# A change to a kernel

A Trainium2 kernel in raw Bass. Each change is traced through the code before it is run; then its result is given, and at the end why.

## The inputs

From the reference program:

~~~python
kernel_name = 'mk_adj_preln_d1_adj_r2_024428'
_drawn_inputs = setup_inputs
def setup_inputs(seed: int=0):
    np.random.seed(seed)
    _w = jnp.asarray
    def _rec_inputs():
        import jax
        import jax.numpy as jnp
        _gk = jax.random.key(seed)
        x = -0.0002928 + 1 * jax.random.normal(jax.random.fold_in(_gk, 1), (8, 1024, 256), jnp.float32)
        _a = jax.random.bernoulli(jax.random.fold_in(_gk, 2), 0.015625, (8, 1024, 1024))
        _a = jnp.logical_or(_a, jnp.swapaxes(_a, -1, -2))
        _a = jnp.logical_or(_a, jnp.eye(1024, dtype=bool))
        adj = _a.astype(jnp.int32)
        return (x, adj)
    x, adj = _rec_inputs()
    def _L0_gnn_setup():
        import jax, jax.numpy as jnp
        import numpy as np
        L = 3
        D = 256
        B, N = (8, 512)
        EPS = 1e-05
        def layernorm(x, gamma, beta):
            mu = jnp.mean(x, axis=-1, keepdims=True)
            var = jnp.var(x, axis=-1, keepdims=True)
            return (x - mu) * jax.lax.rsqrt(var + EPS) * gamma + beta
        key = jax.random.key(seed)
        ks = jax.random.split(key, 12)
        s = 1.0 / np.sqrt(D)
        node_features = jax.random.normal(ks[0], (B, N, D), dtype=jnp.float32)
        adjacency_matrix = jax.random.randint(ks[1], (B, N, N), 0, 2, dtype=jnp.int32)
        return {'node_features': node_features, 'adjacency_matrix': adjacency_matrix, 'attn_w': jax.random.normal(ks[2], (L, 2 * D), dtype=jnp.float32) * (1.0 / np.sqrt(2 * D)), 'attn_b': jax.random.normal(ks[3], (L,), dtype=jnp.float32) * 0.01, 'W1': jax.random.normal(ks[4], (L, D, 4 * D), dtype=jnp.float32) * s, 'b1': jnp.zeros((L, 4 * D), dtype=jnp.float32), 'W2': jax.random.normal(ks[5], (L, 4 * D, D), dtype=jnp.float32) * (1.0 / np.sqrt(4 * D)), 'b2': jnp.zeros((L, D), dtype=jnp.float32), 'g1': jnp.ones((L, D), dtype=jnp.float32), 'beta1': jnp.zeros((L, D), dtype=jnp.float32), 'g2': jnp.ones((L, D), dtype=jnp.float32), 'beta2': jnp.zeros((L, D), dtype=jnp.float32)}
    _L0_gnn_all = _L0_gnn_setup()
    _L0_gnn_in = {k: v for k, v in _L0_gnn_all.items() if k in ('attn_w', 'attn_b', 'W1', 'b1', 'W2', 'b2', 'g1', 'beta1', 'g2', 'beta2')}
    del _L0_gnn_all
    return {'x': x, 'adj': adj, 'L0_gnn_attn_w': _L0_gnn_in['attn_w'], 'L0_gnn_attn_b': _L0_gnn_in['attn_b'], 'L0_gnn_W1': _L0_gnn_in['W1'], 'L0_gnn_b1': _L0_gnn_in['b1'], 'L0_gnn_W2': _L0_gnn_in['W2'], 'L0_gnn_b2': _L0_gnn_in['b2'], 'L0_gnn_g1': _L0_gnn_in['g1'], 'L0_gnn_beta1': _L0_gnn_in['beta1'], 'L0_gnn_g2': _L0_gnn_in['g2'], 'L0_gnn_beta2': _L0_gnn_in['beta2']}
def setup_inputs(seed=0):
    import zlib
    import numpy as np
    out = dict(_drawn_inputs(seed))
    spreads = {'L0_gnn_b1': (0.0, 0.1),
     'L0_gnn_b2': (0.0, 0.1),
     'L0_gnn_g1': (1.0, 0.2),
     'L0_gnn_beta1': (0.0, 0.1),
     'L0_gnn_g2': (1.0, 0.2),
     'L0_gnn_beta2': (0.0, 0.1)}
    factors = {'L0_gnn_attn_b': 192.224}
    for name, (base, spread) in spreads.items():
        noise = np.random.default_rng([zlib.crc32(name.encode()), seed]).standard_normal(out[name].shape)
        drawn = base * np.exp(spread * noise) if base else spread * noise
        out[name] = jnp.asarray(drawn.astype(out[name].dtype))
    for name, factor in factors.items():
        out[name] = (out[name] * factor).astype(out[name].dtype)
    return out
~~~

## The kernel

This version passes the check below. Parts that the changes do not touch are left out, as marked.

~~~python
import concourse.bass as bass
from concourse import mybir
from contextlib import ExitStack
def gnn_kernel(nc, x, adj, attn_w, attn_b, W1, b1, W2, b2, g1, beta1, g2, beta2, out):
    f32, f16, bf16 = mybir.dt.float32, mybir.dt.float16, mybir.dt.bfloat16
    i32, u8 = mybir.dt.int32, mybir.dt.uint8
    ALU, ACT, AX = mybir.AluOpType, mybir.ActivationFunctionType, mybir.AxisListType
    RMAX = bass.bass_isa.ReduceOp.max
    B, N, D = x.shape
    L, F = b1.shape
    P = 128
    NT, DT, FT = N // P, D // P, F // P
    NC, CT = 2, NT // 2
    CN = CT * P
    PAIRS = B // 2
    EPS, SLOPE = 1e-5, 0.2
# ... lines 17 to 26 left out
    with ctx:
        def sb(name, shape, dt):
            return ctx.enter_context(nc.sbuf_tensor(name, shape, dt))
        def sem(name):
            return ctx.enter_context(nc.semaphore(name))
        X = [sb(f"X{s}", [P, NT, D], f32) for s in range(2)]
# ... lines 33 to 37 left out
        PL = sb("PL", [P, NT, N], f16)
        HTH = sb("HTH", [P, DT, CN], f16)
        HTL = sb("HTL", [P, DT, CN], f16)
        GR = 4
# ... lines 42 to 49 stand in the diff
        G1, BB, G2, BE2, WI, WJ = range(6)
        B1 = sb("B1", [P, L * FT], f32)
        GB1 = sb("GB1", [P, 2, L * DT], f32)
        AB = sb("AB", [P, L], f32)
        AB2 = sb("AB2", [P, 1], f32)
        XN = ADJ[:, :, :].bitcast(f32).rearrange("p a n -> p (a n)").rearrange("p (t d) -> p t d", d=D)
        IDF = sb("IDF", [P, P], f32)
        IDB = sb("IDB", [P, P], bf16)
        KP = 3 * 2 * NT
# ... lines 59 to 65 stand in the diff
        SJS = [sb(f"SJS{s}", [P, NT], f32) for s in range(2)]
        MX = sb("MX", [P, NT], f32)
# ... lines 68 to 81 left out
        RSB = sb("RSB", [P, NT], f32)
        NMR = sb("NMR", [P, NT], f32)
        NMB = sb("NMB", [P, NT], f32)
# ... lines 85 to 87 left out
        K = 10 + DT
        AW1, AW2, AH, AG, AXN, AXE, D1, D2, AB_, ABN, GS = range(11)
        LC = sb("LC", [P, L * K], f32)
        VC = sb("VC", [P, K], f32)
        SC = sb("SC", [P, K], f32)
        SB1 = sb("SB1", [P, FT], f32)
        VW = sb("VW", [P, 2, D], f32)
        AX0 = sb("AX0", [P, 1], f32)
        INV = sb("INV", [P, 5], f32)
        R = ctx.enter_context(nc.psum_tensor("R", [P, 4 * 512], f32))
        FB = [ctx.enter_context(nc.psum_tensor(f"FB{i}", [P, 512], f32)) for i in range(2)]
        AC = [ctx.enter_context(nc.psum_tensor(f"AC{i}", [P, 512], f32)) for i in range(2)]
        RU, RV = R[:, 0:N], R[:, N:2 * N]
        RT = R[:, N:N + P // 2].bitcast(bf16)
        RM = [R[:, 512 * i:512 * i + 512].bitcast(bf16) for i in range(4)]
        const_in, const_ready = sem("const_in"), sem("const_ready")
        raw_in, maxes_ready, maxed, halves_ready, halves_out = (
            sem(n) for n in ("raw_in", "maxes_ready", "maxed", "halves_ready", "halves_out"))
        w1_in, w2_in = sem("w1_in"), sem("w2_in")
        x_in = [sem(f"x_in{s}") for s in range(2)]
        adj_in = [sem(f"adj_in{i}") for i in range(2)]
        adj_used, bias_ready, mask_turned, mask_ready = (
            sem(n) for n in ("adj_used", "bias_ready", "mask_turned", "mask_ready"))
        batch_var, batch_rstd, batch_norm = sem("batch_var"), sem("batch_rstd"), sem("batch_norm")
        batch_relu, xn_in, beta_done = sem("batch_relu"), sem("xn_in"), sem("beta_done")
        batch_scored, sp_steps = sem("batch_scored"), sem("sp_steps")
        xo_in, xo_sum, out_done = sem("xo_in"), sem("xo_sum"), sem("out_done")
        acc_full, acc_free = sem("acc_full"), sem("acc_free")
        f_full, f_free = sem("f_full"), sem("f_free")
        var_ready, rstd_ready = sem("var_ready"), sem("rstd_ready")
        nmr_ready, n_ready, r_ready, scored = (
            sem(k) for k in ("nmr_ready", "n_ready", "r_ready", "scored"))
        ht_hi = sem("ht_hi")
        g_hi, ff2_done = sem("g_hi"), sem("ff2_done")
# ... lines 122 to 134 stand in the diff
                eng.wait_ge(s, v)
        def row(k, l):
            return ROWS[:, k, bass.ds(l * D, D)]
# ... lines 138 to 144 left out
        def _(sp):
            for k, t in ((G1, g1), (BB, beta1), (G2, g2), (BE2, beta2)):
                sp.dma_start(ROWS[:, k, :], t.rearrange("l d -> (l d)").partition_broadcast(P)).then_inc(const_in, 16)
            sp.dma_start(VWB[:, :], b2.rearrange("l d -> (l d)").partition_broadcast(P)).then_inc(const_in, 16)
            for k, c in ((WI, 0), (WJ, D)):
                sp.dma_start(ROWS[:, k, :].rearrange("p (l d) -> p l d", l=L),
                             attn_w[:, c:c + D].partition_broadcast(P)).then_inc(const_in, 16)
# ... lines 152 to 163 left out
            for l in range(L):
                need(sp, halves_ready, l)
                sp.dma_start(E[:, 0:2, :], W1_v[l]).then_inc(raw_in, 16)
                sp.dma_start(E[:, 2:4, :].rearrange("p a (c d) -> p (a c) d", d=D), W2_v[l]).then_inc(raw_in, 16)
                if l == 0:
                    for s in range(2):
                        sp.dma_start(X[s][:, :, :], x_v[s]).then_inc(x_in[s], 16)
# ... lines 171 to 173 left out
            sp.wait_ge(halves_ready, L)
            sp.dma_start(halves_dram[L - 1], (PH if L % 2 else PL)[:, :, :]).then_inc(halves_out, 16)
            sp.wait_ge(halves_out, 16 * L)
            for s in range(2):
                load_adj(s, s)
            def body(p, l, it, last):
# ... lines 180 to 183 left out
                if last:
                    nxt = (p + 1) % PAIRS
                    for s in range(2):
# ... lines 187 to 192 left out
                        for c in range(NC):
                            ts = slice(CT * c, CT * c + CT)
                            done = 2 * (2 * p + s) + c
# ... lines 196 to 203 left out
        def _(pool):
            n = [0]
            def link(ins):
                n[0] += 1
                ins.then_inc(g_chain, 1)
                pool.wait_ge(g_chain, n[0])
# ... lines 210 to 218 left out
            for s in range(2):
                pool.memset(XH[s][:, :, D:D + 1], 1.0).then_inc(const_ready, 1)
# ... lines 221 to 225 left out
            def rstd(mv, rs, c, ready, n_ready, done):
                pool.wait_ge(ready, n_ready)
                link(pool.tensor_tensor(VE[:, :], mv[:, CT * c:CT * c + CT, 1], EPSC[:, :], ALU.add))
                pool.tensor_tensor(rs[:, CT * c:CT * c + CT], VE[:, :], NHALF[:, :], ALU.pow).then_inc(done, 1)
                pool.wait_ge(done, n_ready)
# ... lines 231 to 239 left out
            def p_lower(k, j):
                pool.wait_ge(p_hi, NT * k + j + 1)
                pool.tensor_tensor(PL[:, j, :], E[:, j % ER, :], PH[:, j, :], ALU.subtract).then_inc(p_lo, 1)
            for j in range(NT):
                p_lower(0, j)
            def body(p, l, it, last):
                pool.sem_clear(g_chain)
                n[0] = 0
                for s in range(2):
                    U = 2 * it + s
                    def affine(c, ready, n_ready, g, b, done):
                        xs = X[s][:, CT * c:CT * c + CT, :]
                        pool.wait_ge(ready, n_ready)
                        pool.sem_inc(g_chain, 1)
                        n[0] += 1
                        link(pool.tensor_tensor(xs, xs, spread_row(g, l), ALU.mult))
                        ins = pool.tensor_tensor(xs, xs, spread_row(b, l), ALU.add)
                        if done is None:
                            link(ins)
                        else:
                            ins.then_inc(done, 1)
                    def finished(c):
                        rstd(MV, RS, c, var_ready, 4 * U + 3 + c, rstd_ready)
                        affine(c, scored, 2 * U + c + 1, G2, BE2, x_final if c == NC - 1 and not last else None)
                        if last:
                            done = 2 * (2 * p + s) + c
                            pool.wait_ge(xo_in, 16 * done + 16)
                            pool.tensor_tensor(XO[:, :, :], XO[:, :, :], X[s][:, CT * c:CT * c + CT, :],
# ... lines 268 to 277 stand in the diff
                    for j in range(4, 8):
                        p_lower(U + 1, j)
# ... lines 280 to 282 left out
        def _(act):
            n = [0]
            def link(ins):
                n[0] += 1
                ins.then_inc(a_chain, 1)
                act.wait_ge(a_chain, n[0])
            PCOL = AB2[:, 0:1]
            def x_upper(s, k, ax):
                act.wait_ge(x_final, k + 1)
                act.activation(XH[s][:, :, D:D + 1], ax.unsqueeze(1).to_broadcast([P, NT, 1]), ACT.Copy)
                act.activation(XH[s][:, :, 0:D], X[s][:, :, :], ACT.Copy, scale=ax).then_inc(x_hi, 1)
            def batch_rows(v, rows):
                for c in range(NC):
                    act.wait_ge(batch_norm, NC * v + c + 1)
                    for t in range(CT * c, CT * c + CT):
                        ins = act.activation(rows[:, t, :], rows[:, t, :], ACT.Relu,
                                             bias=NMB[:, t:t + 1], scale=RSB[:, t:t + 1])
                    ins.then_inc(batch_relu, 1)
            def batch_mask(s, v):
# ... lines 302 to 320 stand in the diff
                batch_rows(v, X[v])
                act.wait_ge(batch_relu, NC * v + NC)
                act.sem_inc(x_final, 1)
            act.wait_ge(batch_relu, NC * 2)
# ... lines 325 to 332 stand in the diff
                act.sem_clear(a_chain)
                n[0] = 0
                act.wait_ge(ff2_done, 2 * FF_N * it + GR)
                act.activation(SB1[:, :], B1[:, bass.ds(l * FT, FT)], ACT.Copy)
                link(act.activation(SC[:, :], LC[:, bass.ds(l * K, K)], ACT.Copy))
                for s in range(2):
                    U, o = 2 * it + s, 1 - s
                    def normed(c):
                        act.wait_ge(nmr_ready, 2 * U + c + 1)
                        for t in range(CT * c, CT * c + CT):
# ... lines 343 to 381 stand in the diff
                        batch_mask(s, 2 * p + s + 2)
                        act.wait_ge(xo_sum, 2 * (2 * p + s) + 2)
                        act.wait_ge(batch_relu, NC * (2 * p + s + 3))
                        act.activation(X[s][:, :, :], XN, ACT.Copy).then_inc(x_final, 1)
            steps(act, body)
        @block.tensor
        def _(pe):
# ... lines 389 to 395 stand in the diff
                pe.wait_ge(turned_ready, 2 * k + half + 1)
                for q in range(2 * NT if half else NT):
                    ins = pe.matmul(R[:, q * P:(q + 1) * P], SEL[:, q, :], PT[:, :], start=True, stop=True)
                ins.then_inc(rows_ready, 1)
            def batch_mask(s, v, k):
# ... lines 401 to 407 stand in the diff
                                           IDB[:, :])
                    ins.then_inc(mask_turned, 1)
# ... lines 410 to 423 left out
            def body(p, l, it, last):
                for s in range(2):
                    U = 2 * it + s
                    def attend(t):
                        if t == 0:
                            pe.wait_ge(x_hi, U + 1)
# ... lines 430 to 437 stand in the diff
                            pe.matmul(ac[:, 0:D], ph, XL[s][:, j, :], start=False, stop=False,
                                      skip_group_check=True)
# ... lines 440 to 459 stand in the diff
                            pe.matmul(FB[f % 2][:, :], WS[:, 0, cols], hh, start=(d == 0), stop=False)
                            pe.matmul(FB[f % 2][:, :], WS[:, 0, cols], hl, start=False, stop=False)
                            ins = pe.matmul(FB[f % 2][:, :], WS[:, 1, cols], hh, start=False, stop=(d == DT - 1))
                        ins.then_inc(f_full, 1)
# ... lines 464 to 474 stand in the diff
                            gh, gl = (g[:, k % GR, t * P:(t + 1) * P] for g in (GH, GL))
                            pe.matmul(ac, gh, wh, start=(f == 0 and t % 2 == 0), stop=False,
                                      skip_group_check=not (f == 0 and t % 2 == 0))
                            pe.matmul(ac, gh, wl, start=False, stop=False, skip_group_check=True)
                            end = f == FT - 1 and t % 2 == 0
                            ins = pe.matmul(ac, gl, wh, start=False, stop=end, skip_group_check=not end)
                            if f == FT - 1 and t == 0:
# ... lines 482 to 507 stand in the diff
        @block.vector
        def _(dve):
            n = [0]
            def mark(ins):
                n[0] += 1
                ins.then_inc(v_chain, 1)
                return n[0]
            def after(m):
                dve.wait_ge(v_chain, m)
            def link(ins):
                after(mark(ins))
# ... lines 519 to 531 left out
            def row_max(s, k, t):
                link(dve.tensor_tensor_reduce(JUNKN[:, :], RU, BIAS[s][:, t, :], 1.0, OUTSIDE, ALU.add, ALU.max,
                                              MX[:, t:t + 1]))
            def row_parts(s, k, ab):
                link(dve.tensor_scalar(T1[:, :], SI[s][:, :], ab, None, ALU.add))
                link(dve.tensor_tensor(T2[:, :], T1[:, :], MX[:, :], ALU.add))
                link(dve.scalar_tensor_tensor(T2[:, :], T2[:, :], SLOPE, T2[:, :], ALU.mult, ALU.max))
# ... lines 539 to 562 stand in the diff
                                         ALU.mult, ALU.subtract).then_inc(x_lo, 1)
            def batch_bias(s, v, r):
# ... lines 565 to 567 left out
                dve.tensor_tensor(DIAG[:, :], ADJ[:, r % 2, blk], IDF[:, :], ALU.add).then_inc(adj_used, 1)
                dve.wait_ge(adj_used, NT * v + r + 1)
                dve.tensor_scalar(BIAS[s][:, r, blk], DIAG[:, :], 0.0, OUTSIDE, ALU.is_le,
                                  ALU.mult).then_inc(bias_ready, 1)
            def batch_stats(v, rows):
# ... lines 573 to 581 left out
                for c in range(NC):
                    cs = slice(CT * c, CT * c + CT)
                    dve.wait_ge(batch_rstd, NC * v + c + 1)
                    dve.scalar_tensor_tensor(NMB[:, cs], MVB[:, cs, 0], -1.0, RSB[:, cs], ALU.mult,
                                             ALU.mult).then_inc(batch_norm, 1)
            def batch_scores(s, v, rows):
                for c in range(NC):
                    dve.wait_ge(batch_relu, NC * v + c + 1)
                    node_scores(s, c, rows, batch_scored if c == NC - 1 else None)
            dve.memset(AB2[:, :], PSCALE).then_inc(v_chain, 1)
            n[0] += 1
            dve.sem_inc(acc_free, 2)
# ... lines 594 to 600 stand in the diff
            dve.wait_ge(const_in, 16 * CONSTS)
            dve.wait_ge(const_ready, 5)
            for l in range(L):
# ... lines 604 to 607 left out
                def at(k, l=l):
# ... lines 609 to 617 left out
                biggest(6, row(BE2, l)).then_inc(maxes_ready, 1)
# ... lines 619 to 650 left out
                for a, w in enumerate((w1, w2)):
                    hi, lo = (ST[:, 4 * a + 2 * h:4 * a + 2 * h + 2, :].rearrange("p a n -> p (a n)")
                              for h in range(2))
                    link(dve.tensor_scalar(hi, w, sc[:, a:a + 1], None, ALU.mult))
                    link(dve.scalar_tensor_tensor(lo, w, sc[:, a:a + 1], hi, ALU.mult, ALU.subtract))
                dve.sem_inc(halves_ready, 1)
# ... lines 657 to 663 stand in the diff
            for l in range(L):
                link(dve.tensor_copy(LC[:, K * l + AB_:K * l + AB_ + 1], AB[:, l:l + 1]))
                link(dve.tensor_copy(LC[:, K * l + ABN:K * l + ABN + 1], AB[:, (l + 1) % L:(l + 1) % L + 1]))
# ... lines 667 to 678 left out
            dve.wait_ge(rows_ready, 1)
            for t in range(NT):
                row_max(0, 0, t)
            row_parts(0, 0, AB[:, 0:1])
# ... lines 683 to 693 stand in the diff
                n[0] = 0
                dve.wait_ge(f_free, 2 * FB_N * it + 2)
                dve.tensor_copy(VC[:, :], LC[:, bass.ds(l * K, K)])
                link(dve.tensor_copy(VW[:, :, :], ROWS[:, WI:WJ + 1, bass.ds(0 if last else (l + 1) * D, D)]))
                for s in range(2):
# ... lines 699 to 707 stand in the diff
                        ins = dve.bn_aggr(MV[:, t, :], BN[:, t, :])
# ... lines 709 to 735 stand in the diff
                        dve.scalar_tensor_tensor(GL[:, g % GR, :], FB[f % 2][:, :], VC[:, AG:AG + 1],
                                                 GH[:, g % GR, :], ALU.mult, ALU.subtract).then_inc(f_free, 1)
                    def fed(c):
                        dve.wait_ge(r_ready, 2 * U + c + 1)
                        ms = []
                        for q in range(CT):
                            t = CT * c + q
                            if q == 0:
                                dve.wait_ge(acc_full, FULL_N * U + NT + c + 1)
                            if q == 2:
                                dve.wait_ge(ff2_done, FF_N * U + FT * (c + 1) + GR)
                            ins = dve.scalar_tensor_tensor(X[s][:, t, :], AC[q // 2][:, (q % 2) * D:(q % 2 + 1) * D],
# ... lines 748 to 835 stand in the diff
_INS = ['x', 'adj', 'L0_gnn_attn_w', 'L0_gnn_attn_b', 'L0_gnn_W1', 'L0_gnn_b1', 'L0_gnn_W2', 'L0_gnn_b2',
        'L0_gnn_g1', 'L0_gnn_beta1', 'L0_gnn_g2', 'L0_gnn_beta2']
# ... lines 838 to 856 left out
~~~

## The check

Each version is built for the chip and then run in the instruction-level simulator with its race detector on. The run must end, and the outputs must be finite and agree with the reference within bounds. A version can fail by a data race, a semaphore race, a deadlock, NaN or inf, wrong values, a read of memory that it has not written, or a refusal by the build. The simulator fills memory that was never written with NaN and refuses most reads of bytes that still belong to an earlier tile. The race detector takes semaphore waits and drains, with what follows from them, as order. Queue order serves between TensorE's matmuls and transposes, except in the row-tile case below; on another engine it does not order a compute instruction's write after an earlier compute instruction's read, whatever the distance. It also counts as data races, when nothing orders them, two engines on one PSUM bank and 32-partition quadrant, reads included; two matmuls from different row tiles of one tiling mode into one bank and quadrant; and two Pool instructions in which different Q7 cores both read or both write the same 16 partitions, the cores being counted from each operand's start partition. A wait on an engine's compute instruction covers its earlier compute instructions. Most reads of SBUF or PSUM bytes last written under another tensor's name are refused, padding included.

## Change 1, to the kernel above

~~~diff
--- before.py
+++ after.py
@@ -42,8 +42,9 @@
         GH = sb("GH", [P, GR, CN], f16)
         GL = sb("GL", [P, GR, CN], f16)
         WS = sb("WS", [P, 4, WN], f16)
-        ER = 4
-        E = sb("E", [P, ER + 2, N], f32)
+        ER = 5
+        E = sb("E", [P, ER, N], f32)
+        US = sb("US", [P, N], f32)
         ADJ = sb("ADJ", [P, 2, N], i32)
         XO = sb("XO", [P, CT, D], f32)
         ROWS = sb("ROWS", [P, 6, L * D], f32)
@@ -59,7 +60,7 @@
         SEL = sb("SEL", [KP, 2 * NT, P], bf16)
         NHALF = sb("NHALF", [P, CT], f32)
         JUNKN = sb("JUNKN", [P, N], bf16)
-        JUNK = JUNKN[:, 0:2 * D].bitcast(f32)
+        JUNK = [JUNKN[:, 2 * D * i:2 * D * (i + 1)].bitcast(f32) for i in range(2)]
         DIAG = sb("DIAG", [P, P], f32)
         SI = [sb(f"SI{s}", [P, NT], f32) for s in range(2)]
         SJ = [sb(f"SJ{s}", [P, NT], f32) for s in range(2)]
@@ -122,13 +123,13 @@
         x_final, x_hi, x_lo = sem("x_final"), sem("x_hi"), sem("x_lo")
         parts_ready, parts_turned, turned_ready, rows_ready = (
             sem(n) for n in ("parts_ready", "parts_turned", "turned_ready", "rows_ready"))
-        exps, e_max = sem("exps"), sem("e_max")
+        exps, e_max, u_copied = sem("exps"), sem("e_max"), sem("u_copied")
         p_f, p_hi, p_lo = sem("p_f"), sem("p_hi"), sem("p_lo")
         v_chain, a_chain, g_chain = sem("v_chain"), sem("a_chain"), sem("g_chain")
-        ACC_N, FB_N = NT + 2 * NC, NC * (DT + FT)
-        FULL_N = NT + NC
+        ACC_N, FB_N = NT - 2 + 2 * NC, 2 + NC * (DT + FT)
+        FULL_N, FF1_N = NT + NC, NC * (DT + FT)
         CONSTS = 11
-        VWB = E[:, ER, 0:L * D]
+        VWB = E[:, 4, 0:L * D]
         FF_N = NC * FT
         def need(eng, s, v):
             if not (isinstance(v, int) and v <= 0):
@@ -268,10 +269,10 @@
                                                ALU.add).then_inc(xo_sum, 1)
                     rstd(MV, RS, 0, var_ready, 4 * U + 1, rstd_ready)
                     rstd(MV, RS, 1, var_ready, 4 * U + 2, rstd_ready)
-                    affine(0, f_full, FB_N * U + DT, G1, BB, r_ready)
+                    affine(0, f_full, FF1_N * U + DT, G1, BB, r_ready)
                     for j in range(0, 4):
                         p_lower(U + 1, j)
-                    affine(1, f_full, FB_N * U + (DT + FT) + DT, G1, BB, r_ready)
+                    affine(1, f_full, FF1_N * U + (DT + FT) + DT, G1, BB, r_ready)
                     finished(0)
                     if last:
                         batch(2 * p + s + 2)
@@ -302,19 +303,16 @@
                 for j in range(NT):
                     act.wait_ge(mask_turned, NT * v + j + 1)
                     act.activation(MASK[s][:, j, :], RM[j % 4], ACT.Relu, bias=PCOL).then_inc(mask_ready, 1)
+            def copy_u(k):
+                act.wait_ge(rows_ready, 2 * k + 2)
+                need(act, e_max, NT * k)
+                act.activation(US[:, :], RU, ACT.Copy).then_inc(u_copied, 1)
             def exp_tile(s, k, j):
-                act.wait_ge(p_lo, NT * k + j + 1)
-                act.activation(E[:, j % ER, :], RU, ACT.Exp, bias=SJ[s][:, j:j + 1]).then_inc(exps, 1)
                 act.wait_ge(e_max, NT * k + j + 1)
-                act.activation(E[:, ER + j % 2, :], RV, ACT.Exp, bias=SJS[s][:, j:j + 1]).then_inc(exps, 1)
+                act.activation(E[:, j % ER, :], E[:, j % ER, :], ACT.Exp, bias=SJ[s][:, j:j + 1]).then_inc(exps, 1)
             def p_upper(k, j):
                 act.wait_ge(p_f, NT * k + j + 1)
                 act.activation(PH[:, j, :], E[:, j % ER, :], ACT.Copy).then_inc(p_hi, 1)
-            def exp_group(s, k, js):
-                if js[0] == 0:
-                    act.wait_ge(rows_ready, 2 * k + 2)
-                for j in js:
-                    exp_tile(s, k, j)
             act.wait_ge(const_in, 16 * CONSTS)
             act.wait_ge(const_ready, 5)
             for v in range(2):
@@ -325,8 +323,10 @@
             x_upper(0, 0, AX0[:, :])
             for v in range(2):
                 batch_mask(v, v)
+            copy_u(0)
             for js in (range(0, 4), range(4, 8)):
-                exp_group(0, 0, js)
+                for j in js:
+                    exp_tile(0, 0, j)
                 for j in js:
                     p_upper(0, j)
             def body(p, l, it, last):
@@ -343,39 +343,48 @@
                             ins = act.activation(X[s][:, t, :], X[s][:, t, :], ACT.Identity,
                                                  bias=NMR[:, t:t + 1], scale=RS[:, t:t + 1])
                         ins.then_inc(n_ready, 1)
-                    def ht_upper(c):
-                        for d in range(DT):
-                            act.wait_ge(f_full, FB_N * U + (DT + FT) * c + d + 1)
-                            act.activation(HTH[:, d, :], FB[d % 2][:, :], ACT.Copy,
-                                           scale=SC[:, GS + d:GS + d + 1]).then_inc(ht_hi, 1)
+                    def ht_upper(c, d):
+                        act.wait_ge(f_full, FF1_N * U + (DT + FT) * c + d + 1)
+                        act.activation(HTH[:, d, :], FB[d % 2][:, :], ACT.Copy,
+                                       scale=SC[:, GS + d:GS + d + 1]).then_inc(ht_hi, 1)
                     def gelu(c, f):
                         k = FT * c + f
-                        act.wait_ge(f_full, FB_N * U + (DT + FT) * c + DT + f + 1)
+                        act.wait_ge(f_full, FF1_N * U + (DT + FT) * c + DT + f + 1)
                         link(act.activation(FB[f % 2][:, :], FB[f % 2][:, :], ACT.Gelu,
                                             bias=SB1[:, f:f + 1], scale=SC[:, D1:D1 + 1]))
                         act.wait_ge(ff2_done, FF_N * U + k + 1)
                         act.activation(GH[:, k % GR, :], FB[f % 2][:, :], ACT.Copy,
                                        scale=SC[:, AG:AG + 1]).then_inc(g_hi, 1)
                     normed(0)
-                    ht_upper(0)
-                    normed(1)
+                    ht_upper(0, 0)
+                    ht_upper(0, 1)
                     gelu(0, 0)
                     gelu(0, 1)
-                    exp_group(o, U + 1, range(0, 4))
+                    copy_u(U + 1)
+                    for j in range(0, 4):
+                        exp_tile(o, U + 1, j)
+                    normed(1)
                     gelu(0, 2)
                     for j in range(0, 4):
                         p_upper(U + 1, j)
                         gelu(0, 3 + j)
+                    ht_upper(1, 0)
                     gelu(0, 7)
-                    x_upper(o, U + 1, SC[:, AXN:AXN + 1] if s else SC[:, AXE:AXE + 1])
-                    ht_upper(1)
+                    ht_upper(1, 1)
                     gelu(1, 0)
                     gelu(1, 1)
-                    exp_group(o, U + 1, range(4, 8))
+                    for j in range(4, 8):
+                        exp_tile(o, U + 1, j)
                     gelu(1, 2)
-                    for j in range(4, 8):
-                        p_upper(U + 1, j)
-                        gelu(1, j - 1)
+                    p_upper(U + 1, 4)
+                    gelu(1, 3)
+                    x_upper(o, U + 1, SC[:, AXN:AXN + 1] if s else SC[:, AXE:AXE + 1])
+                    gelu(1, 4)
+                    p_upper(U + 1, 5)
+                    gelu(1, 5)
+                    p_upper(U + 1, 6)
+                    gelu(1, 6)
+                    p_upper(U + 1, 7)
                     gelu(1, 7)
                     if last:
                         batch_rows(2 * p + s + 2, XN)
@@ -389,7 +398,7 @@
             def turn_parts(k, half, masks):
                 pe.wait_ge(parts_ready, 2 * k + half + 1)
                 if half == 0:
-                    need(pe, exps, 2 * NT * k)
+                    need(pe, e_max, NT * k)
                     need(pe, mask_ready, masks)
                 pe.transpose(RT, PARTW[:, :], IDB[:, :]).then_inc(parts_turned, 1)
             def spread(k, half):
@@ -401,7 +410,7 @@
                 pe.wait_ge(bias_ready, NT * v + NT)
                 for j in range(NT):
                     if j == 0:
-                        need(pe, exps, 2 * NT * k)
+                        need(pe, e_max, NT * k)
                     need(pe, mask_ready, NT * v + j - 3)
                     for r in range(NT):
                         ins = pe.transpose(RM[j % 4][:, r * P:(r + 1) * P], BIAS[s][:, r, j * P:(j + 1) * P],
@@ -430,8 +439,11 @@
                             pe.wait_ge(x_lo, U + 1)
                             pe.wait_ge(p_hi, NT * (U + 1))
                             pe.wait_ge(p_lo, NT * (U + 1) + ER)
-                        pe.wait_ge(acc_free, ACC_N * U + t + 1)
-                        ac = AC[t % 2]
+                        if t < 2:
+                            pe.wait_ge(f_free, FB_N * U + t + 1)
+                        else:
+                            pe.wait_ge(acc_free, ACC_N * U + t - 1)
+                        ac = (FB if t < 2 else AC)[t % 2]
                         for j in range(NT):
                             ph, pl = PH[:, j, t * P:(t + 1) * P], PL[:, j, t * P:(t + 1) * P]
                             pe.matmul(ac[:, 0:D + 1], ph, XH[s][:, j, :], start=(j == 0), stop=False)
@@ -440,20 +452,20 @@
                             ins = pe.matmul(ac[:, 0:D + 1], pl, XH[s][:, j, :], start=False, stop=(j == NT - 1),
                                             skip_group_check=(j < NT - 1))
                         ins.then_inc(acc_full, 1)
-                    def turn_h(c):
-                        pe.wait_ge(n_ready, 2 * U + c + 1)
-                        for d in range(DT):
-                            pe.wait_ge(f_free, FB_N * U + (DT + FT) * c + d + 1)
-                            for t in range(CT):
-                                ins = pe.transpose(FB[d % 2][:, t * P:(t + 1) * P],
-                                                   X[s][:, CT * c + t, d * P:(d + 1) * P], IDF[:, :])
-                            ins.then_inc(f_full, 1)
+                    def turn_h(c, d):
+                        if d == 0:
+                            pe.wait_ge(n_ready, 2 * U + c + 1)
+                        pe.wait_ge(f_free, FB_N * U + (DT + FT) * c + d + 3)
+                        for t in range(CT):
+                            ins = pe.transpose(FB[d % 2][:, t * P:(t + 1) * P],
+                                               X[s][:, CT * c + t, d * P:(d + 1) * P], IDF[:, :])
+                        ins.then_inc(f_full, 1)
                     def first(c, f):
                         if f == 0:
                             pe.wait_ge(ht_hi, 4 * U + 2 * c + 2)
                             if s == 0 and c == 0:
                                 pe.wait_ge(w1_in, 16 * it + 16)
-                        pe.wait_ge(f_free, FB_N * U + (DT + FT) * c + DT + max(f + 1, 2))
+                        pe.wait_ge(f_free, FB_N * U + (DT + FT) * c + DT + max(f + 1, 2) + 2)
                         for d in range(DT):
                             cols = slice(d * F + f * P, d * F + (f + 1) * P)
                             hh, hl = HTH[:, d, :], HTL[:, d, :]
@@ -464,11 +476,11 @@
                     def second(c, f):
                         k = FT * c + f
                         if f == 0:
-                            pe.wait_ge(acc_free, ACC_N * U + NT + 2 * c + 2)
+                            pe.wait_ge(acc_free, ACC_N * U + NT + 2 * c)
                             if s == 0 and c == 0:
                                 pe.wait_ge(w2_in, 16 * it + 16)
                         pe.wait_ge(g_hi, FF_N * U + k + 1)
-                        pe.wait_ge(f_free, FB_N * U + (DT + FT) * c + DT + f + 3)
+                        pe.wait_ge(f_free, FB_N * U + (DT + FT) * c + DT + f + 5)
                         wh, wl = (WS[:, a, f * D:(f + 1) * D] for a in (2, 3))
                         for t in (range(CT) if f < FT - 1 else (1, 0, 3, 2)):
                             ac = AC[t // 2][:, (t % 2) * D:(t % 2 + 1) * D]
@@ -482,26 +494,34 @@
                                 ins.then_inc(acc_full, 1)
                         ins.then_inc(ff2_done, 1)
                     masks = NT * (2 * p + 2) + (NT if last and s else 0)
-                    attend(0)
+                    for t in range(4):
+                        attend(t)
                     turn_parts(U + 1, 0, masks)
-                    attend(1)
                     spread(U + 1, 0)
-                    for t in range(2, 6):
-                        attend(t)
-                    turn_h(0)
+                    attend(4)
+                    attend(5)
+                    turn_h(0, 0)
+                    turn_h(0, 1)
                     attend(6)
+                    first(0, 0)
+                    first(0, 1)
                     attend(7)
-                    for c in range(NC):
-                        first(c, 0)
-                        for f in range(1, FT):
-                            first(c, f)
-                            if c == 0 and f == 1:
-                                turn_parts(U + 1, 1, masks)
-                                spread(U + 1, 1)
-                            second(c, f - 1)
-                        if c == 0:
-                            turn_h(1)
-                        second(c, FT - 1)
+                    turn_parts(U + 1, 1, masks)
+                    spread(U + 1, 1)
+                    second(0, 0)
+                    for f in range(2, FT):
+                        first(0, f)
+                        if f < FT - 1:
+                            second(0, f - 1)
+                    turn_h(1, 0)
+                    second(0, FT - 2)
+                    turn_h(1, 1)
+                    second(0, FT - 1)
+                    first(1, 0)
+                    for f in range(1, FT):
+                        first(1, f)
+                        second(1, f - 1)
+                    second(1, FT - 1)
                     if last:
                         batch_mask(s, 2 * p + s + 2, U + 2)
             steps(pe, body)
@@ -539,24 +559,36 @@
                 dve.tensor_tensor(UV[:, 0, :], T1[:, :], T2[:, :], ALU.subtract)
                 link(dve.scalar_tensor_tensor(UV[:, 1, :], T1[:, :], SLOPE, T2[:, :], ALU.mult, ALU.subtract))
                 split_parts()
-            def larger(k, j):
-                dve.wait_ge(exps, 2 * NT * k + 2 * j + 2)
-                dve.tensor_tensor(E[:, j % ER, :], E[:, j % ER, :], E[:, ER + j % 2, :], ALU.max).then_inc(e_max, 1)
+            def larger(s, k, j):
+                if j == 0:
+                    dve.wait_ge(u_copied, k + 1)
+                if j == 0 or j >= ER:
+                    dve.wait_ge(p_lo, NT * k + ER + max(j - ER + 1, 0))
+                dve.scalar_tensor_tensor(E[:, j % ER, :], RV, SJS[s][:, j:j + 1], US[:, :], ALU.add,
+                                         ALU.max).then_inc(e_max, 1)
             def masked(s, k, j):
-                dve.wait_ge(e_max, NT * k + j + 3)
+                dve.wait_ge(exps, NT * k + j + 1)
                 dve.scalar_tensor_tensor(E[:, j % ER, :], E[:, j % ER, :], 1.0, MASK[s][:, j, :], ALU.min,
                                          ALU.mult).then_inc(p_f, 1)
-            def node_scores(s, c, rows, done=None):
-                for t in range(CT * c, CT * c + CT):
-                    for k, to in ((0, SI), (1, SJ)):
-                        link(dve.tensor_tensor_reduce(JUNK, rows[:, t, :], VW[:, k, :], 1.0, 0.0, ALU.mult, ALU.add,
-                                                      to[s][:, t:t + 1]))
+            def scores(s, t, rows, used):
+                for k, to in ((0, SI), (1, SJ)):
+                    if used[k]:
+                        after(used[k])
+                    used[k] = mark(dve.tensor_tensor_reduce(JUNK[k], rows[:, t, :], VW[:, k, :], 1.0, 0.0, ALU.mult,
+                                                            ALU.add, to[s][:, t:t + 1]))
+            def scores_end(s, c, done=None):
+                after(n[0])
                 cs = slice(CT * c, CT * c + CT)
-                ins = dve.tensor_scalar(SJS[s][:, cs], SJ[s][:, cs], SLOPE, None, ALU.mult)
+                ins = dve.tensor_scalar(SJS[s][:, cs], SJ[s][:, cs], SLOPE - 1.0, None, ALU.mult)
                 if done is None:
                     link(ins)
                 else:
                     ins.then_inc(done, 1)
+            def node_scores(s, c, rows, done=None):
+                used = [n[0], n[0]]
+                for t in range(CT * c, CT * c + CT):
+                    scores(s, t, rows, used)
+                scores_end(s, c, done)
             def x_lower(s, k, ax):
                 dve.wait_ge(x_hi, k + 1)
                 dve.scalar_tensor_tensor(XL[s][:, :, :], X[s][:, :, :], ax, XH[s][:, :, 0:D],
@@ -594,7 +626,6 @@
             dve.sem_inc(f_free, 2)
             dve.sem_inc(ff2_done, GR)
             dve.sem_inc(p_lo, ER)
-            dve.sem_inc(e_max, 2)
             link(dve.memset(UV[:, :, :], 0.0))
             link(dve.memset(PARTW[:, :], 0.0))
             link(dve.memset(AX0[:, :], 2.0 ** 9))
@@ -657,7 +688,7 @@
             link(dve.tensor_tensor(ROWS[:, BB, :], ROWS[:, BB, :], VWB, ALU.add))
             for l in range(1, L):
                 for k in (WI, WJ):
-                    link(dve.tensor_tensor_reduce(JUNK, row(k, l), row(BE2, l - 1), 1.0, 0.0, ALU.mult, ALU.add,
+                    link(dve.tensor_tensor_reduce(JUNK[0], row(k, l), row(BE2, l - 1), 1.0, 0.0, ALU.mult, ALU.add,
                                                   RC[:, 0:1]))
                     link(dve.tensor_tensor(AB[:, l:l + 1], AB[:, l:l + 1], RC[:, 0:1], ALU.add))
                     link(dve.tensor_tensor(row(k, l), row(k, l), row(G2, l - 1), ALU.mult))
@@ -683,11 +714,10 @@
             turned(0, 1)
             dve.wait_ge(mask_ready, NT * 2)
             dve.wait_ge(halves_out, 16 * L)
-            for j in range(NT):
-                larger(0, j)
-                if j % ER:
-                    masked(0, 0, j - 1)
-                if j % ER == ER - 1:
+            for js in (range(0, 4), range(4, 8)):
+                for j in js:
+                    larger(0, 0, j)
+                for j in js:
                     masked(0, 0, j)
             def body(p, l, it, last):
                 dve.sem_clear(v_chain)
@@ -699,9 +729,12 @@
                     U, o = 2 * it + s, 1 - s
                     k = U + 1
                     ab = VC[:, AB_:AB_ + 1] if s == 0 else VC[:, ABN:ABN + 1]
-                    def stats(t, written=None):
-                        if written is not None:
-                            dve.wait_ge(acc_free, written)
+                    def stats(t, attend=False):
+                        if attend:
+                            if t < 2:
+                                dve.wait_ge(f_free, FB_N * U + t + 3)
+                            else:
+                                dve.wait_ge(acc_free, ACC_N * U + t + 1)
                         return mark(dve.bn_stats(BN[:, t, :], X[s][:, t, :]))
                     def aggregate(t, m):
                         after(m)
@@ -709,27 +742,26 @@
                         if t % CT == CT - 1:
                             ins.then_inc(var_ready, 1)
                     def attended(t):
-                        ac = AC[t % 2]
+                        ac = (FB if t < 2 else AC)[t % 2]
                         dve.wait_ge(acc_full, FULL_N * U + t + 1)
                         m = mark(dve.reciprocal(RC[:, t:t + 1], ac[:, D:D + 1]))
-                        b = stats(t - 1, ACC_N * U + t + 2) if t % CT else None
+                        b = stats(t - 1, True) if t % CT else None
                         after(m)
                         dve.scalar_tensor_tensor(X[s][:, t, :], ac[:, 0:D], RC[:, t:t + 1], X[s][:, t, :],
-                                                 ALU.mult, ALU.add).then_inc(acc_free, 1)
+                                                 ALU.mult, ALU.add).then_inc(f_free if t < 2 else acc_free, 1)
                         if b:
                             aggregate(t - 1, b)
                         if t % CT == CT - 1:
-                            aggregate(t, stats(t, ACC_N * U + t + 3))
+                            aggregate(t, stats(t, True))
                     def shift(c):
                         cs = slice(CT * c, CT * c + CT)
                         dve.wait_ge(rstd_ready, 4 * U + c + 1)
                         dve.scalar_tensor_tensor(NMR[:, cs], MV[:, cs, 0], -1.0, RS[:, cs], ALU.mult,
                                                  ALU.mult).then_inc(nmr_ready, 1)
-                    def ht_lower(c):
-                        for d in range(DT):
-                            dve.wait_ge(ht_hi, 4 * U + 2 * c + d + 1)
-                            dve.scalar_tensor_tensor(HTL[:, d, :], FB[d % 2][:, :], VC[:, GS + d:GS + d + 1],
-                                                     HTH[:, d, :], ALU.mult, ALU.subtract).then_inc(f_free, 1)
+                    def ht_lower(c, d):
+                        dve.wait_ge(ht_hi, 4 * U + 2 * c + d + 1)
+                        dve.scalar_tensor_tensor(HTL[:, d, :], FB[d % 2][:, :], VC[:, GS + d:GS + d + 1],
+                                                 HTH[:, d, :], ALU.mult, ALU.subtract).then_inc(f_free, 1)
                     def gelu_lower(c, f):
                         g = FT * c + f
                         dve.wait_ge(g_hi, FF_N * U + g + 1)
@@ -748,88 +780,101 @@
                                                            VC[:, D2:D2 + 1], X[s][:, t, :], ALU.mult, ALU.add)
                             if q % 2:
                                 ins.then_inc(acc_free, 1)
-                        dve.wait_ge(acc_free, ACC_N * U + NT + 2 * c + 4)
+                        dve.wait_ge(acc_free, ACC_N * U + NT + 2 * c + 2)
                         ms = [stats(CT * c + q) for q in range(CT)]
                         for q in range(CT):
                             aggregate(CT * c + q, ms[q])
-                    def tail(c):
+                    def tail_rows(c):
                         dve.wait_ge(rstd_ready, 4 * U + 3 + c)
                         for t in range(CT * c, CT * c + CT):
                             ins = dve.tensor_scalar(X[s][:, t, :], X[s][:, t, :], MV[:, t, 0:1], RS[:, t:t + 1],
                                                     ALU.subtract, ALU.mult)
-                        if last:
-                            ins.then_inc(scored, 1)
-                        else:
-                            link(ins)
-                            node_scores(s, c, X[s], scored)
+                            if t < CT * c + CT - 1 or not last:
+                                at = mark(ins)
+                            else:
+                                ins.then_inc(scored, 1)
+                        return [0 if last else at, 0 if last else at]
+                    def tail_scores(t, used):
+                        if not last:
+                            scores(s, t, X[s], used)
+                            if t % CT == CT - 1:
+                                scores_end(s, t // CT, scored)
                     node_parts(o, k)
                     attended(0)
+                    attended(1)
+                    attended(2)
                     turned(k, 0)
-                    attended(1)
+                    attended(3)
                     dve.wait_ge(rows_ready, 2 * k + 1)
-                    attended(2)
+                    shift(0)
                     row_max(o, k, 0)
+                    attended(4)
                     row_max(o, k, 1)
-                    attended(3)
                     row_max(o, k, 2)
-                    shift(0)
-                    attended(4)
+                    attended(5)
                     row_max(o, k, 3)
                     row_max(o, k, 4)
-                    attended(5)
+                    ht_lower(0, 0)
+                    ht_lower(0, 1)
+                    attended(6)
                     row_max(o, k, 5)
-                    ht_lower(0)
-                    attended(6)
                     row_max(o, k, 6)
+                    row_max(o, k, 7)
+                    row_parts(o, k, ab)
                     attended(7)
-                    row_max(o, k, 7)
-                    shift(1)
-                    row_parts(o, k, ab)
                     turned(k, 1)
                     gelu_lower(0, 0)
+                    dve.wait_ge(mask_ready, NT * (2 * p + 2) + (NT if last and s else 0))
+                    larger(o, k, 0)
                     gelu_lower(0, 1)
-                    dve.wait_ge(mask_ready, NT * (2 * p + 2) + (NT if last and s else 0))
-                    larger(k, 0)
-                    larger(k, 1)
+                    larger(o, k, 1)
+                    shift(1)
+                    larger(o, k, 2)
+                    larger(o, k, 3)
                     masked(o, k, 0)
+                    masked(o, k, 1)
                     gelu_lower(0, 2)
-                    larger(k, 2)
-                    masked(o, k, 1)
+                    masked(o, k, 2)
                     gelu_lower(0, 3)
-                    larger(k, 3)
-                    masked(o, k, 2)
+                    masked(o, k, 3)
                     gelu_lower(0, 4)
-                    masked(o, k, 3)
+                    larger(o, k, 4)
                     gelu_lower(0, 5)
+                    larger(o, k, 5)
                     gelu_lower(0, 6)
+                    ht_lower(1, 0)
                     gelu_lower(0, 7)
-                    x_lower(o, k, VC[:, AXN:AXN + 1] if s else VC[:, AXE:AXE + 1])
-                    ht_lower(1)
+                    ht_lower(1, 1)
+                    larger(o, k, 6)
+                    fed(0)
+                    gelu_lower(1, 0)
+                    larger(o, k, 7)
+                    gelu_lower(1, 1)
+                    used = tail_rows(0)
                     if last:
                         for r in range(NT):
                             batch_bias(s, 2 * p + s + 2, r)
-                    gelu_lower(1, 0)
-                    fed(0)
-                    gelu_lower(1, 1)
-                    tail(0)
-                    if last:
                         dve.wait_ge(xn_in, 16 * (2 * p + s + 1))
                         batch_stats(2 * p + s + 2, XN)
-                    larger(k, 4)
-                    larger(k, 5)
                     masked(o, k, 4)
+                    masked(o, k, 5)
                     gelu_lower(1, 2)
-                    larger(k, 6)
-                    masked(o, k, 5)
+                    tail_scores(0, used)
+                    masked(o, k, 6)
                     gelu_lower(1, 3)
-                    larger(k, 7)
-                    masked(o, k, 6)
+                    tail_scores(1, used)
+                    masked(o, k, 7)
                     gelu_lower(1, 4)
-                    masked(o, k, 7)
-                    for f in range(5, FT):
-                        gelu_lower(1, f)
+                    x_lower(o, k, VC[:, AXN:AXN + 1] if s else VC[:, AXE:AXE + 1])
+                    gelu_lower(1, 5)
+                    tail_scores(2, used)
+                    gelu_lower(1, 6)
+                    tail_scores(3, used)
+                    gelu_lower(1, 7)
                     fed(1)
-                    tail(1)
+                    used = tail_rows(1)
+                    for t in range(CT, NT):
+                        tail_scores(t, used)
                     if last:
                         batch_scores(s, 2 * p + s + 2, XN)
             steps(dve, body)
~~~

### Trace

1. The diff, in order.
- Buffers: `ER = 5`, `E` drops to ER rows, and `US` [P, N] f32 is new. `JUNK` becomes two halves of `JUNKN`.
- Counters: `u_copied` is new. With NT=8, NC=2, DT=2, FT=8: `ACC_N` = 10, `FB_N` = 22, `FULL_N` = 10, `FF1_N` = 20. `VWB` moves to `E[:, 4]`.
- Pool: the `f_full` thresholds use `FF1_N`.
- ACT: `copy_u`, one `Exp` per tile, `ht_upper(c, d)`, and a new order.
- PE: the `exps` waits become `e_max`; attend tiles 0 and 1 use FB; `turn_h(c, d)`; new order.
- DVE: new `larger`, `masked` and scores; the seed of `e_max` is gone; attended tiles 0 and 1 increment `f_free`; `ht_lower(c, d)`; new order.

2. Space. E had 6 rows. It now has 5, and US adds one of the same bytes, so the sum is unchanged. `JUNK[i]` is `JUNKN[:, 512i:512(i+1)]` in bf16, which bitcasts to 256 f32 = D. The second half ends at 1024 = N, in bounds.

3. New operands. `copy_u` reads PSUM `RU` and writes SBUF `US` on ACT. `larger` takes one PSUM tensor (`RV`), an SBUF pointer scalar and SBUF `US`. The Trainium skill allows a Vector instruction one tensor input from PSUM, so this is legal. Algebra: max(u, v + (SLOPE-1)·sj) + sj equals max(u+sj, v+SLOPE·sj), which matches `SJS` scaled by `SLOPE - 1.0`.

4. `acc_free` is seeded with 2. `attend(2)` waits 10U+1 and `attend(3)` waits 10U+2, the values after the previous `fed(1)`. `attended(2)` raises it to 10U+3, which is what `attend(4)` waits for. After `attended(7)` it is 10U+8, the wait of `second(0, 0)`. `fed(0)` gives 10U+10, the wait of `second(1, 0)`. The counts agree.

5. E slots. `p_lo` is seeded with 5. `larger(…, 0)` waits 8k+5, so every earlier `p_lower` is done. j=5 waits 8k+6, after `p_lower(k, 0)`, the last reader of slot 0. j=7 waits 8k+8, after j=2. `exp_tile` waits `e_max` 8k+j+1 and `masked` waits `exps` 8k+j+1, one increment each per tile. The slots close. `US` is overwritten by `copy_u(k)` only after `e_max` 8k, when all earlier `larger` reads are complete.

6. `f_full` is raised on PE by turn_h(0,0), turn_h(0,1), first(0,0..7), turn_h(1,0), turn_h(1,1), first(1,0..7). That is 20 per U in the order the waits assume: gelu(0,7) waits 20U+10, ht_upper(1,0) waits 20U+11, and Pool's second affine waits 20U+12. These close.

7. `f_free`, first half. The seed is 2. `attend(0)` waits 22U+1, and the previous `gelu_lower(1, 6)`, the last user of FB0, makes exactly that value. `attend(1)` waits 22U+2. `attended(0)` and `attended(1)` raise it to 22U+3 and 22U+4, the waits of turn_h(0,0) and turn_h(0,1). Both `ht_lower` calls give 22U+6, where `first(0, 0)` waits. `gelu_lower(0, 0)` gives 22U+7, met by `second(0, 0)` and `first(0, 2)`. `gelu_lower(0, 6)` gives 22U+13.

8. `f_free`, chunk boundary. Does the DVE order still match the numbers? DVE issues `gelu_lower(0, 6)`, `ht_lower(1, 0)`, `gelu_lower(0, 7)`, `ht_lower(1, 1)`. Each ends in `.then_inc(f_free, 1)`:
- `gelu_lower(0, 6)`: 22U+13
- `ht_lower(1, 0)`: 22U+14
- `gelu_lower(0, 7)`: 22U+15
- `ht_lower(1, 1)`: 22U+16

PE issues turn_h(1,0), second(0,6), turn_h(1,1), second(0,7). `turn_h(1, 0)` waits 22U+10+0+3 = 22U+13, which covers FB0. `turn_h(1, 1)` waits 22U+10+1+3 = 22U+14. It needs FB1 free, meaning `gelu_lower(0, 7)` done, yet `ht_lower(1, 0)` supplies 14.

9. Does another wait protect FB1 there? `turn_h` waits on `n_ready` only when d == 0. `second(0, 6)`, ahead of it on PE, waits `g_hi` 16U+7, which is gelu(0,6), and `f_free` 22U+2+6+5 = 22U+13. ACT runs ht_upper(1,0), then gelu(0,7), then ht_upper(1,1). The wait at 14 therefore covers ACT only up to ht_upper(1,0). ACT's in-place Gelu on `FB[1]`, its Copy to `GH`, and DVE's `gelu_lower(0, 7)` read of `FB[1]` are all unordered with the transposes into `FB[1]`. That is a data race on one PSUM bank and its quadrants. The Trainium skill also counts concurrent access by two engines to one bank and quadrant as a collision.

10. `second(0, 7)` waits `g_hi` 16U+8, which covers GH slot 3, and `f_free` 22U+2+7+5 = 22U+14. GL slot 7 % 4 = 3 is written by `gelu_lower(0, 7)`, whose increment is 15. PE's `pe.matmul(ac, gl, wh, …)` may read `GL[:, 3]` before or during that write. The intervening `turn_h(1, 1)` adds no stronger wait. This is a second, independent race, in SBUF.

11. Does the wait order return later? `first(1, 0)` waits 22U+10+2+2+2 = 22U+16, reached after `ht_lower(1, 1)`, so the total rejoins the expected count. Only the two waits at 14 are off by one producer. In chunk 1 the gelu_lower calls run without interleaving: `second(1, 7)` waits 22U+24, which is `gelu_lower(1, 7)`.

12. Could a deadlock come before this? PE runs attend 0 to 3 before `turn_parts(U+1, 0)`; DVE needs attended(0..2) and then `turned`. attend(4) and attend(5) need attended(2) and attended(3), both available. `copy_u` needs `rows_ready` 2k+2, from `spread(U + 1, 1)` after attend(7), which needs attended(5). `exp_tile(2)` and `exp_tile(3)` precede `normed(1)`, and DVE's `shift(1)` precedes `larger(2)` without needing ACT. Pool's affine(0) needs f_full 20U+2, then p_lower follows `p_hi`. `larger(5)` needs p_lower(0), fed by `p_upper(0)` after gelu(0,2). `fed(0)` needs second(0,7), which needs only DVE work issued before it. No cycle appears.

13. Scores: `used[k]` makes each write to `JUNK[k]` wait for its previous use, and `after(n[0])` precedes the SJS write. In `tail_rows`, every X row is marked before scoring. These close.

14. Forecast: the order `ht_lower(1, 0)` before `gelu_lower(0, 7)` lets `f_free` 22U+14 stand for the wrong completion. FB1 in `turn_h(1, 1)` and GL slot 3 in `second(0, 7)` are then unordered, already at U=0. The increments come from one engine in one sequence, so the symptom should be a data race rather than a semaphore race. Wrong values could follow only behind it.

Verdict before the run: it fails with a data race (chance of passing: 4 in 100).

### Result

The version failed with a data race.

~~~text
PsumBankConflict: PSUM bank conflict (core 0): PE WRITE(FB1) and the earlier Activation READ(FB1) both use PSUM bank 5, partitions 0-31, and nothing orders them: the earlier instruction is Activation instruction #89 and engine PE is only synchronized with Activation instructions through #87.
Prior Instruction I-1262 : ACT Activation wait:S[ff2_done]>=R[Activation_tmp_1259] out=[dt.float16@GH_set+1536:[[2048, 128], [1, 512]]] in=[dt.float32@FB1_set:[[512, 128], [1, 512]], 0, dt.float32@SC_set+3:[[12, 128], [1, 1]], 0] func=ActivationFunctionType.Copy  update:S[g_hi]++1
Current Instruction I-2981 :  PE Matmult wait:S[f_free]>=R[PE_tmp_2978] out=[dt.float32@FB1_set:[[512, 128], [1, 128]]] in=[dt.float32@IDF_set:[[128, 128], [1, 128]], dt.float32@X0_set+1152:[[2048, 128], [1, 128]]] start_tensor_calc=True stop_tensor_calc=True is_transpose=True tile_size=(128, 128) tile_position=(0, 0) 
~~~

## Trying a fix

Steps 8 and 9 found this fault: `turn_h(1, 1)` is I-2981, writing FB1, and `gelu(0, 7)`'s Copy into GH is Activation #89, while `f_free` 14 covers only #87, `ht_upper(1, 0)`. Step 10 adds GL slot 3. The repair must make 14 mean `gelu_lower(0, 7)`; one DVE swap serves both waits.

~~~diff
--- before.py
+++ after.py
@@ -843,6 +843,6 @@
                     larger(o, k, 5)
                     gelu_lower(0, 6)
+                    gelu_lower(0, 7)
                     ht_lower(1, 0)
-                    gelu_lower(0, 7)
                     ht_lower(1, 1)
                     larger(o, k, 6)
~~~

`gelu_lower(0, 7)` now brings `f_free` to 22U+14, so both waits at 14 cover FB1 and GL slot 3. The two `ht_lower` calls give 15 and 16, which `first(1, 0)` expects. No deadlock should follow: `gelu(0, 7)` needs only `turn_h(1, 0)`, at 13, and older work. No count or buffer changes. The remaining risk is a second fault hidden by the first, above all in the last-layer batch path, whose lines are partly left out. Chance of passing: 87 in 100.

The patched version passed the check.

The run confirms the swap, although the patched version was not run on a chip. It cures the fault: both waits at 22U+14 now stand for `gelu_lower(0, 7)`. It gives up DVE's `ht_lower(1, 0)` ahead of `gelu_lower(0, 7)`; the orders on ACT and PE stay. The "must" in the try is too strong: by the code, PE could be mended instead, with `turn_h(1, 1)` and `second(0, 7)` each waiting for 22U+15. That was not run.

## Why change 1 failed

The deciding rule comes from the code: a count guards a buffer only if reaching the value waited for implies that the buffer's last user is done, so where the increments come from one engine in one sequence, the value must be made by that user or by an increment ordered after it. Before the change, DVE ran `gelu_lower(0, 7)` ahead of the whole `ht_lower(1)`, so it was `gelu_lower(0, 7)` that made the value at which the d=1 transposes of `turn_h(1)` and `second(0, 7)` were let through.

The bank rule comes from the message and the Trainium skill's PSUM page. A chip could be harmed: the bank may collide, and the transposes may overwrite FB1 before it is read. Chip behaviour was not run.

The trace in hindsight. The forecast was right. Steps 8 and 9 decided it, and the message confirms step 9's limit on ACT. One remark in step 1 is false: `VWB` does not move, since `E[:, ER, 0:L * D]` with `ER = 4` was already row 4 of `E`; nothing later rests on it.

The second fault, in step 10, is real by the code but not named by the message. The patched version does not have it, and no run tested it alone.

The passing run supports the simulator-side closings of steps 3 to 7, 12 and 13 for the lines that the patch leaves as they were. It settles nothing about the chip.

To carry over. When one engine's compute calls that increment one shared counter are interleaved in a new order, list which call makes each value and check that every wait's number is made by the last user of the buffer it guards, or by an increment ordered after that user, or that another wait covers that user. A total that agrees again later does not show that the waits in between are right.
